# A change to a kernel

A Trainium2 kernel in Tile for eight cores. Each change is traced through the code before it is run; then its result is given, and at the end why.

## The inputs

From the reference program:

~~~python
kernel_name = 'mk_cond_resid_d2_seqx_r4_352840'
~~~

The reference program's inputs, by name, type and shape, before any split over the cores:

~~~text
x: bfloat16 [4, 512, 512]
fside_BxSx1_0: bfloat16 [4, 512, 1]
cond_2048: bfloat16 [4, 512]
L1_cond_ada_w: bfloat16 [512, 3072]
L1_cond_ada_b: bfloat16 [3072]
L1_cond_qkv_w: bfloat16 [512, 6144]
L1_cond_qkv_b: bfloat16 [6144]
L1_cond_out_w: bfloat16 [2048, 512]
L1_cond_out_b: bfloat16 [512]
L1_cond_ffn_w1: bfloat16 [512, 2048]
L1_cond_ffn_b1: bfloat16 [2048]
L1_cond_ffn_w2: bfloat16 [2048, 512]
L1_cond_ffn_b2: bfloat16 [512]
~~~

## The kernel

This version passes the check below.

~~~python
from concourse import mybir
import concourse.bass as bass
from concourse.libnrt import PhysicalAddress, logical_to_physical_core_id, get_dma_mask_from_physical
dt = mybir.dt
F32, BF, I32 = dt.float32, dt.bfloat16, dt.int32
A = mybir.AluOpType
ACT = mybir.ActivationFunctionType
X = mybir.AxisListType.X
POOL, SP, DVE, ACTE, PE = (getattr(mybir.EngineType, n) for n in ("Pool", "SP", "DVE", "Activation", "PE"))
H = 8
SCALE = 128.0 ** -0.5
BIG = -3.0e38
K_TOP = 5120.0
NK = 64
NT = 16
KUP = 45.0
HALF = 30.0
WARM1, WARM2 = 5, 9
GEL = 0.64
EST = 4.744 / 512.0 ** 3
def input_shard_spec():
    b = ("core_a", "core_b")
    return {
        "x": (b, None, None),
        "fside_BxSx1_0": (b, None, None),
        "cond_2048": (b, None),
        "L1_cond_out_w": ("hbm", None),
    }
def _peer(arm, r):
    lg = arm.logical - arm.logical % 8 + r
    ph = logical_to_physical_core_id(lg, arm.node_id_4, trn_type="TRN2")
    pa = PhysicalAddress.from_phys(ph)
    return dict(pid=pa.pnc, routing_id=pa.rid, dma_engine_mask=get_dma_mask_from_physical(arm.pa.phys, ph))
def kernel(tc, ins, outs):
    nc = tc.nc
    out = outs[0]
    ins = {k: t[tuple(slice(None) for _ in t.shape)] for k, t in ins.items()}
    from contextlib import ExitStack
    with ExitStack() as es:
        pool = es.enter_context(tc.sbuf_pool(name="sb", bufs=1))
        wk = es.enter_context(tc.sbuf_pool(name="wk", bufs=3))
        psS = es.enter_context(tc.psum_pool(name="psS", bufs=2))
        psT = es.enter_context(tc.psum_pool(name="psT", bufs=2))
        psO = es.enter_context(tc.psum_pool(name="psO", bufs=2))
        psQ = es.enter_context(tc.psum_pool(name="psQ", bufs=2))
        recv = pool.tile([128, 2, 512], BF, name="recv")
        al = pool.tile([128, 2, 8, 512], BF, name="al")
        xb = pool.tile([128, 4, 512], BF, name="xb")
        vec8 = pool.tile([16, 128], BF, name="vec8")
        vec = pool.tile([64, 128], BF, name="vec")
        rows = pool.tile([128, 4, 512], BF, name="rows")
        tb = pool.tile([128, 512], BF, name="tb")
        wada = pool.tile([128, 4, 3072], BF, name="wada")
        wqkv = pool.tile([128, 4, 3, 1024], BF, name="wqkv")
        wo = pool.tile([128, 8, 512], BF, name="wo")
        w1 = pool.tile([128, 4, 2048], BF, name="w1")
        w2 = pool.tile([128, 16, 512], BF, name="w2")
        x_in = ins["x"][0]
        fs = ins["fside_BxSx1_0"].flatten().rearrange("(j p) -> j p", p=128)
        qw = ins["L1_cond_qkv_w"].rearrange("(k p) (t n) -> p k t n", p=128, t=3)
        qb = ins["L1_cond_qkv_b"].rearrange("(t h p) -> t h p", t=3, p=128)
        ab = ins["L1_cond_ada_b"].rearrange("(r p) -> r p", p=128)
        wa = ins["L1_cond_ada_w"].rearrange("(k p) n -> p k n", p=128)
        for arm in tc.SwitchCoreId([SP], n=128):
            hf = arm.logical % 2
            o0, o1 = hf * 256, (1 - hf) * 256
            nc.sync.dma_start(out=xb[:, 0:2, :], in_=x_in[o0:o0 + 256].rearrange("(j p) m -> p j m", p=128))
            nc.sync.dma_start(out=xb[:, 2:4, :], in_=x_in[o1:o1 + 256].rearrange("(j p) m -> p j m", p=128))
            nc.sync.dma_start(out=vec8[0:2, :], in_=fs[hf * 2:hf * 2 + 2])
            nc.sync.dma_start(out=vec8[2:4, :], in_=fs[2 - hf * 2:4 - hf * 2])
            nc.sync.dma_start(out=vec8[4:8, :], in_=ins["cond_2048"].flatten().rearrange("(j p) -> j p", p=128))
            nc.sync.dma_start(out=vec8[8:16, :], in_=ab[0:8])
            nc.sync.dma_start(out=tb[:], in_=ins["cond_2048"][0].partition_broadcast(128))
            nc.sync.dma_start(out=wada[:, :, 0:1024], in_=wa[:, :, 0:1024])
            for t in (2, 0, 1):
                nc.sync.dma_start(out=wqkv[:, :, t, :], in_=qw[:, :, t, hf * 1024:hf * 1024 + 1024])
            for t in (0, 2):
                nc.sync.dma_start(out=vec[t * 8:t * 8 + 8, :], in_=qb[t, hf * 8:hf * 8 + 8])
            nc.sync.dma_start(out=vec[8:16, :], in_=ab[12:20])
            nc.sync.dma_start(out=vec[24:40, :], in_=ins["L1_cond_ffn_b1"].rearrange("(r p) -> r p", p=128))
            nc.sync.dma_start(out=wada[:, :, 1024:3072], in_=wa[:, :, 1024:3072])
            nc.sync.dma_start(out=rows[:, 0, :], in_=ab[8:12].flatten().partition_broadcast(128))
            nc.sync.dma_start(out=rows[:, 1, :], in_=ab[20:24].flatten().partition_broadcast(128))
            nc.sync.dma_start(out=rows[:, 2, :], in_=ins["L1_cond_out_b"].partition_broadcast(128))
            nc.sync.dma_start(out=rows[:, 3, :], in_=ins["L1_cond_ffn_b2"].partition_broadcast(128))
            nc.sync.dma_start(out=w2[:], in_=ins["L1_cond_ffn_w2"].rearrange("(k p) n -> p k n", p=128))
            nc.sync.dma_start(out=wo[:], in_=ins["L1_cond_out_w"].rearrange("(h p) n -> p h n", p=128))
            nc.sync.dma_start(out=w1[:], in_=ins["L1_cond_ffn_w1"].rearrange("(k p) n -> p k n", p=128))
        onesf = pool.tile([128, 128], F32, name="onesf")
        onesb = pool.tile([128, 128], BF, name="onesb")
        ident = pool.tile([128, 128], BF, name="ident")
        nc.vector.memset(onesb[:], 1.0)
        nc.vector.memset(onesf[:], 1.0)
        nc.gpsimd.affine_select(out=ident[:], in_=onesb[:], pattern=[[-1, 128]], compare_op=A.is_equal, fill=0.0, base=0, channel_multiplier=1)
        iot = pool.tile([128, NK], F32, name="iot")
        ioti = pool.tile([128, NK], I32, name="ioti")
        nc.gpsimd.iota(ioti[:], pattern=[[1, NK]], base=1, channel_multiplier=0)
        nc.gpsimd.tensor_copy(iot[:], ioti[:])
        cst = pool.tile([128, 4], F32, name="cst")
        nc.vector.memset(cst[:, 0:1], 1e-6)
        nc.vector.memset(cst[:, 1:2], -0.5)
        nc.vector.memset(cst[:, 2:3], K_TOP - 131072.0 - 0.5)
        nc.scalar.preload_act_table_set("natural_log_exp_and_others")
        wz = pool.tile([128, 512], BF, name="wz")
        nc.vector.memset(wz[:], 0.0)
        own = pool.tile([128, 2], F32, name="own")
        for arm in tc.SwitchCoreId([POOL], n=128):
            for h in range(2):
                nc.gpsimd.memset(own[:, h:h + 1], BIG if arm.logical % 2 == h else 0.0)
        ms = es.enter_context(ExitStack())
        ms.enter_context(tc.manual_schedule(engines={DVE, ACTE, PE}))
        sm = pool.tile([128, 44], F32, name="sm")
        Z, cn, nmx = sm[:, 0:4], sm[:, 4:8], sm[:, 8:12]
        (thb, tha, nthb, hi, ssum, ssum2, st, st2, hi2, Rk, base, m1, lo1, m2, tau, e1, e2, e3) = (sm[:, i:i + 1] for i in range(12, 30))
        abst = sm[:, 30:32]
        ss = sm[:, 36:39]
        dum = psS.tile([128, 512], F32, name="dum", tag="s")
        def keep_warm(n):
            for _ in range(n):
                nc.tensor.matmul(dum[:], ident[:], wz[:], start=True, stop=True)
        pv = psO.tile([128, 16], BF, name="pv", tag="o")
        sf = pool.tile([128, 16], F32, name="sf")
        v8 = pool.tile([128, 4], BF, name="v8")
        condT = v8[:]
        E = pool.tile([128, 4, 512], F32, name="E", tag="t0")
        adj = pool.tile([128, 4, 512], F32, name="adj", tag="t1")
        kk = pool.tile([128, 2, 4, 512], BF, name="kk", tag="t4")
        mk = pool.tile([128, 2, 4, 512], BF, name="mk", tag="t5")
        z = pool.tile([128, 4, 512], F32, name="z", tag="t6")
        mh = pool.tile([128, 2, 2, 256], BF, name="mh")
        mq = pool.tile([128, 2, 2, 128], BF, name="mq")
        nm0 = pool.tile([128, 4], F32, name="nm0")
        th = pool.tile([128, 1], F32, name="th")
        G = pool.tile([128, NK], F32, name="G")
        def rowmax(g):
            J = slice(2 * g, 2 * g + 2)
            nc.vector.tensor_tensor(mh[:, g], xb[:, J, 0:256], xb[:, J, 256:512], A.max)
            nc.vector.tensor_tensor(mq[:, g], mh[:, g, :, 0:128], mh[:, g, :, 128:256], A.max)
            nc.vector.tensor_reduce(nmx[:, J], mq[:, g], X, A.max, negate=True)
            for j in (2 * g, 2 * g + 1):
                nc.scalar.activation(E[:, j, :], xb[:, j, :], ACT.Exp, bias=nmx[:, j:j + 1], accum_out=Z[:, j:j + 1])
        def adjrow(j):
            nc.vector.scalar_tensor_tensor(adj[:, j, :], E[:, j, :], cn[:, j:j + 1], tb[:], A.mult, A.mult)
        pcol = psO.tile([128, 1], F32, name="pcol", tag="o")
        def count(j):
            nc.vector.tensor_scalar(mk[:, 0, j, :], adj[:, j, :], th[:], None, A.is_ge)
            for c in range(4):
                nc.tensor.matmul(pcol[:], mk[:, 0, j, c * 128:c * 128 + 128], onesb[:, 0:1], start=(j + c == 0), stop=(j + c == 6))
        def mean0(j):
            xc = wk.tile([128, 512], BF, name="xc", tag="p")
            nc.scalar.activation(xc[:], xb[:, j, :], ACT.Copy, scale=-1.0 / 512, accum_out=nm0[:, j:j + 1])
        rowmax(0)
        nc.tensor.transpose(pv[:], vec8[:], ident[0:16, 0:16])
        nc.vector.tensor_copy(sf[:], pv[:])
        nc.vector.tensor_copy(v8[:], sf[:, 4:8])
        nc.vector.tensor_reduce(abst, sf[:, 0:8].rearrange("p (a b) -> p a b", a=2), X, A.add, apply_absolute_value=True)
        pe = psO.tile([128, 2], F32, name="pe", tag="o")
        nc.tensor.matmul(pe[:], onesf[:], abst, start=True, stop=True)
        rowmax(1)
        for arm in tc.SwitchCoreId([POOL], n=128):
            for j in range(4):
                c = ((j + 2 * (arm.logical % 2)) % 4) * 128
                nc.gpsimd.affine_select(out=E[:, j, c:c + 128], in_=E[:, j, c:c + 128], pattern=[[-1, 128]], compare_op=A.not_equal, fill=0.0, base=0, channel_multiplier=1)
        nc.gpsimd.tensor_tensor(E[:, 3, :], E[:, 3, :], tb[:], A.mult)
        nc.vector.reciprocal(cn[:, 0:2], Z[:, 0:2])
        nc.vector.tensor_tensor(cn[:, 0:2], cn[:, 0:2], sf[:, 0:2], A.mult)
        adjrow(0)
        nc.vector.reciprocal(cn[:, 2:4], Z[:, 2:4])
        adjrow(1)
        nc.vector.tensor_tensor(cn[:, 2:4], cn[:, 2:4], sf[:, 2:4], A.mult)
        pes = sm[:, 32:34]
        nc.vector.tensor_copy(pes, pe[:])
        adjrow(2)
        nc.vector.tensor_scalar(th[:], pes[:, 0:1], pes[:, 1:2], EST, A.mult, A.mult)
        mean0(0)
        nc.scalar.activation(adj[:, 3, :], E[:, 3, :], ACT.Copy, scale=cn[:, 3:4])
        nc.gpsimd.tensor_scalar(thb, th[:], GEL / K_TOP, None, A.mult)
        nc.gpsimd.tensor_scalar(tha, th[:], 1.0 - (K_TOP - KUP) * GEL / K_TOP, None, A.mult)
        nc.gpsimd.tensor_scalar(nthb, thb, -1.0, None, A.mult)
        nc.gpsimd.tensor_scalar(st, thb, 2.0 * HALF / NK, None, A.mult)
        nc.gpsimd.tensor_scalar(st2, st, 1.0 / NK, None, A.mult)
        nc.gpsimd.tensor_scalar(G[:], iot[:], st, None, A.mult)
        ada = pool.tile([128, 16], F32, name="ada")
        pas = pool.tile([128, 16], F32, name="pas")
        shb = pool.tile([128, 8], BF, name="shb")
        def cond_cols(i0):
            pa = psS.tile([128, 8], F32, name="pa", tag="s")
            for i in range(8):
                col = (i + i0 * 3 // 2) * 128
                for k in range(4):
                    nc.tensor.matmul(pa[:, i:i + 1], wada[:, k, col:col + 128], condT[:, k:k + 1], start=(k == 0), stop=(k == 3))
            return pa
        pa0 = cond_cols(0)
        nc.scalar.activation(pas[:, 0:8], pa0[:], ACT.Copy)
        nc.gpsimd.tensor_tensor(ada[:, 0:8], pas[:, 0:8], sf[:, 8:16], A.add)
        nc.gpsimd.tensor_scalar(ada[:, 4:8], ada[:, 4:8], 1.0, None, A.add)
        nc.gpsimd.tensor_copy(shb[:, 0:4], ada[:, 0:4])
        count(0)
        count(1)
        count(2)
        count(3)
        for j in range(1, 4):
            mean0(j)
        ccol = pool.tile([128, 1], BF, name="ccol")
        nc.vector.tensor_copy(ccol[:], pcol[:])
        pc = psO.tile([128, 1], F32, name="pc", tag="o")
        nc.tensor.matmul(pc[:], onesb[:], ccol[:], start=True, stop=True)
        nc.vector.tensor_scalar(hi, pc[:], thb, tha, A.mult, A.add)
        pbq = psT.tile([128, 16], F32, name="pbq", tag="t")
        pbs = pool.tile([128, 16], F32, name="pbs")
        def shifted(t, o):
            for h in range(8):
                for k in range(4):
                    nc.tensor.matmul(pbq[:, o + h:o + h + 1], wqkv[:, k, t, h * 128:h * 128 + 128], shb[:, k:k + 1], start=(k == 0), stop=(k == 3))
        shifted(2, 8)
        keep_warm(WARM1)
        for i, J in enumerate((slice(3, 4), slice(2, 3), slice(0, 2))):
            nc.scalar.activation(kk[:, 1, J, :], adj[:, J, :], ACT.Sign, scale=-1.0, bias=hi, accum_out=ss[:, i:i + 1])
        c24 = pool.tile([128, 24], F32, name="c24")
        c8 = pool.tile([128, 8], F32, name="c8")
        nc.vector.scalar_tensor_tensor(z[:, 0:2, :], adj[:, 0:2, :], hi, adj[:, 0:2, :], A.is_lt, A.mult)
        for j in (3, 2):
            nc.gpsimd.tensor_tensor(z[:, j, :], kk[:, 1, j, :], adj[:, j, :], A.mult)
        nc.gpsimd.tensor_scalar(hi2, thb, -(HALF + 0.5), hi, A.mult, A.add)
        nc.vector.max(c24[:, 0:8], z[:, 0:2, :])
        nc.vector.max(c24[:, 8:16], z[:, 3, :])
        nc.vector.max(c24[:, 16:24], z[:, 2, :])
        nc.vector.max(c8[:], c24[:])
        T = pool.tile([128, 2, NK], F32, name="T")
        cmp = pool.tile([128, 2, 8, NK], BF, name="cmp")
        pf = psO.tile([128, 1], F32, name="pf", tag="o")
        for i in range(3):
            nc.tensor.matmul(pf[:], onesf[:], ss[:, i:i + 1], start=(i == 0), stop=(i == 2))
        nc.scalar.activation(Rk, pf[:], ACT.Identity, scale=0.5, bias=cst[:, 2:3])
        nc.scalar.activation(base, Rk, ACT.Identity, scale=nthb, bias=hi2)
        nc.scalar.activation(T[:, 0, :], G[:], ACT.Identity, bias=base)
        nc.gpsimd.tensor_scalar(e1, Rk, 0.0, None, A.is_lt)
        nc.gpsimd.tensor_scalar(e2, hi, 0.0, None, A.is_le)
        nc.gpsimd.tensor_tensor(e2, e1, e2, A.add)
        shifted(0, 0)
        nc.scalar.activation(pbs[:], pbq[:], ACT.Copy)
        for k in range(4):
            nc.scalar.activation(wqkv[:, k, 2, :], wqkv[:, k, 2, :], ACT.Copy, scale=ada[:, 4 + k:5 + k])
        bad8 = pool.tile([128, 1], BF, name="bad8")
        badi = pool.tile([128, 1], I32, name="badi")
        pb8 = psQ.tile([128, 1], F32, name="pb8", tag="q")
        for rd, (mm, nlo, stp, off) in enumerate(((m1, lo1, st, base), (m2, tau, st2, lo1))):
            pk = psO.tile([128, NK], F32, name="pk", tag="o")
            nc.vector.tensor_tensor(cmp[:, rd], T[:, rd, :].unsqueeze(1).to_broadcast([128, 8, NK]), c8[:].unsqueeze(2).to_broadcast([128, 8, NK]), A.is_le)
            for i in range(8):
                nc.tensor.matmul(pk[:], onesb[:], cmp[:, rd, i, :], start=(i == 0), stop=(i == 7))
            for k in (2 * rd, 2 * rd + 1):
                nc.vector.tensor_scalar(wqkv[:, k, 0, :], wqkv[:, k, 0, :], ada[:, 4 + k:5 + k], None, A.mult)
            if rd == 1:
                nc.vector.tensor_scalar(e3, m1, 0.5, e2, A.is_lt, A.add)
                nc.vector.tensor_tensor(bad8[:], c8[:, 7:8], lo1, A.is_ge)
                nc.tensor.matmul(pb8[:], onesb[:], bad8[:], start=True, stop=True)
            jk = wk.tile([128, NK], BF, name="jk", tag="jk")
            nc.vector.tensor_scalar(jk[:], pk[:], Rk, None, A.is_ge, A.add, accum_out=mm)
            nc.vector.tensor_scalar(nlo, mm, stp, off, A.mult, A.add)
            if rd == 0:
                nc.vector.tensor_scalar(T[:, 1, :], iot[:], st2, lo1, A.mult, A.add)
        nc.vector.tensor_scalar(badi[:], pb8[:], e3, 0.5, A.add, A.is_gt)
        for k in range(4):
            nc.gpsimd.tensor_scalar(wqkv[:, k, 1, :], wqkv[:, k, 1, :], ada[:, 4 + k:5 + k], 1.0, A.mult, A.mult)
        keep_warm(WARM2)
        xp = pool.tile([128, 4, 512], F32, name="xp")
        lnw = pool.tile([128, 4, 8], F32, name="lnw")
        def mask(j):
            nc.vector.scalar_tensor_tensor(xp[:, j, :], adj[:, j, :], tau, xb[:, j, :], A.is_ge, A.add, accum_out=lnw[:, j, 0:1])
        mask(0)
        rv = nc.values_load(badi[0:1, 0:1], engines=[DVE], min_val=0, max_val=1)
        xw = pool.tile([128, 4, 32], F32, name="xw")
        wv = pool.tile([128, 8], F32, name="wv")
        with tc.If(rv), tc.tile_critical(name="slow_topk"):
            V, D = nc.vector, nc.vector.drain
            lo_, t_, s_ = (wv[:, i:i + 1] for i in range(3))
            xa, xt, xg, xx = (xw[:, i, :] for i in range(4))
            dneg = z[:, 0, 0:256].rearrange("p (h c) -> p h c", h=2)
            def quads(op):
                D()
                V.transpose(xt, xa)
                D()
                V.tensor_reduce(t_, xt, X, op)
                D()
                for q in range(4):
                    V.tensor_copy(xg[0:32, q:q + 1], wv[32 * q:32 * q + 32, 1:2])
                D()
                V.tensor_reduce(wv[0:32, 1:2], xg[0:32, 0:4], X, op)
                D()
            def spread(n, op, dst):
                V.tensor_copy(xt[0:32, :], wv[0:32, 1:2].to_broadcast([32, 32]))
                D()
                V.transpose(xx[0:32, :], xt[0:32, :])
                D()
                V.tensor_reduce(wv[0:32, 3:4], xx[0:32, 0:n], X, op)
                D()
                for q in range(4):
                    V.tensor_copy(wv[32 * q:32 * q + 32, dst:dst + 1], wv[0:32, 3:4])
                D()
            V.memset(xw[:], 0.0)
            D()
            for h in range(2):
                V.tensor_scalar(dneg[:, h, :], ident[:], own[:, h:h + 1], None, A.mult)
            V.tensor_reduce(xa[:, 0:1], adj[:].rearrange("p a b -> p (a b)"), X, A.max, apply_absolute_value=True)
            quads(A.max)
            spread(32, A.max, 4)
            for h in range(2):
                for j in range(4):
                    c = ((j + 2 * h) % 4) * 128
                    V.tensor_tensor(adj[:, j, c:c + 128], adj[:, j, c:c + 128], dneg[:, h, :], A.add)
                D()
            V.tensor_scalar(lo_, wv[:, 4:5], -1.0, None, A.mult)
            V.tensor_scalar(s_, wv[:, 4:5], 2.001 / NT, None, A.mult)
            D()
            with V.Fori(0, 9):
                V.tensor_scalar(T[:, 0, 0:NT], iot[:, 0:NT], 1.0, s_, A.subtract, A.mult)
                D()
                V.tensor_scalar(T[:, 0, 0:NT], T[:, 0, 0:NT], lo_, None, A.add)
                D()
                for k in range(NT):
                    V.tensor_scalar(mk[:, k % 2], adj[:], T[:, 0, k:k + 1], None, A.is_ge, A.add, accum_out=xa[:, k:k + 1])
                    if k % 2:
                        D()
                quads(A.add)
                V.tensor_scalar(wv[0:32, 1:2], wv[0:32, 1:2], K_TOP, None, A.is_ge)
                D()
                spread(NT, A.add, 5)
                V.tensor_scalar(wv[:, 5:6], wv[:, 5:6], 1.0, s_, A.subtract, A.mult)
                D()
                V.tensor_tensor(lo_, lo_, wv[:, 5:6], A.add)
                V.tensor_scalar(s_, s_, 1.0 / NT, None, A.mult)
                D()
            V.tensor_copy(tau, lo_)
            D()
            mask(0)
        def biases():
            pv2 = psT.tile([128, 40], BF, name="pv2", tag="t")
            nc.tensor.transpose(pv2[:], vec[0:40, :], ident[0:40, 0:40])
            nc.scalar.activation(bias[:], pv2[:], ACT.Copy)
            nc.gpsimd.tensor_tensor(bias[:, 0:8], bias[:, 0:8], pbs[:, 0:8], A.add)
            nc.gpsimd.tensor_tensor(bias[:, 16:24], bias[:, 16:24], pbs[:, 8:16], A.add)
        bias = pool.tile([128, 40], F32, name="bias")
        gate = pool.tile([128, 2, 512], BF, name="gate")
        gb = pool.tile([128, 2, 512], F32, name="gb")
        condB = pool.tile([128, 4, 128], BF, name="condB")
        nc.gpsimd.tensor_copy(condB[:], condT.unsqueeze(2).to_broadcast([128, 4, 128]))
        def gates():
            for g in range(2):
                pg = psQ.tile([128, 512], F32, name="pg", tag="q")
                for k in range(4):
                    nc.tensor.matmul(pg[:], condB[:, k, :], wada[:, k, 1024 + g * 1536:1536 + g * 1536], start=(k == 0), stop=(k == 3))
                nc.vector.tensor_tensor(gate[:, g, :], pg[:], rows[:, g, :], A.add)
                nc.gpsimd.tensor_tensor(gb[:, g, :], rows[:, 2 + g, :], gate[:, g, :], A.mult)
        def fold2(h):
            nc.vector.tensor_tensor(w2[:, h, :], w2[:, h, :], gate[:, 1, :], A.mult)
        x1T = pool.tile([128, 4, 512], BF, name="x1T", tag="t3")
        v = pool.tile([128, 4, 1024], BF, name="v", tag="t4")
        def stats(j):
            L = [lnw[:, j, i:i + 1] for i in range(8)]
            sq = wk.tile([128, 512], BF, name="sq", tag="p")
            nc.scalar.activation(sq[:], xp[:, j, :], ACT.Square, bias=nm0[:, j:j + 1], accum_out=L[1])
            nc.gpsimd.tensor_scalar(L[2], L[0], 1.0 / 512, None, A.mult)
            nc.vector.tensor_scalar(L[3], L[0], 1.0 / 512, nm0[:, j:j + 1], A.mult, A.add)
            nc.vector.scalar_tensor_tensor(L[4], L[3], L[3], cst[:, 0:1], A.mult, A.subtract, reverse1=True)
            nc.scalar.activation(L[5], L[1], ACT.Ln, scale=1.0 / 512, bias=L[4])
            nc.scalar.activation(L[6], L[5], ACT.Exp, scale=-0.5)
        def xhat(j):
            xh = wk.tile([128, 512], BF, name="xh", tag="xh")
            nc.vector.tensor_scalar(xh[:], xp[:, j, :], lnw[:, j, 2:3], lnw[:, j, 6:7], A.subtract, A.mult)
            pt = psT.tile([128, 4, 128], BF, name="pt", tag="t")
            for k in range(4):
                nc.tensor.transpose(pt[:, k, :], xh[:, k * 128:k * 128 + 128], ident[:])
            return pt
        def evac(j, pt):
            nc.vector.tensor_copy(x1T[:, :, j * 128:j * 128 + 128], pt[:])
        def values(j):
            for g in range(2):
                pq = psQ.tile([128, 512], F32, name="pq", tag="q")
                for k in range(4):
                    nc.tensor.matmul(pq[:], x1T[:, k, j * 128:j * 128 + 128], wqkv[:, k, 2, g * 512:g * 512 + 512], start=(k == 0), stop=(k == 3))
                if g and j > 1:
                    nc.vector.tensor_copy(v[:, j, g * 512:g * 512 + 512], pq[:])
                else:
                    nc.scalar.activation(v[:, j, g * 512:g * 512 + 512], pq[:], ACT.Copy)
        stats(0)
        mask(1)
        stats(1)
        p0 = xhat(0)
        mask(2)
        stats(2)
        evac(0, p0)
        p1 = xhat(1)
        mask(3)
        stats(3)
        values(0)
        evac(1, p1)
        p2 = xhat(2)
        values(1)
        evac(2, p2)
        p3 = xhat(3)
        values(2)
        evac(3, p3)
        values(3)
        ms.close()
        biases()
        qT = pool.tile([128, H, 512], BF, name="qT", tag="t6")
        kT = pool.tile([128, H, 512], BF, name="kT", tag="t5")
        aT = pool.tile([128, H, 512], BF, name="aT", tag="t1")
        def qk(h):
            for t, dst in ((0, qT), (1, kT)):
                pq = psQ.tile([128, 512], F32, name="pq", tag="q")
                for k in range(4):
                    nc.tensor.matmul(pq[:], wqkv[:, k, t, h * 128:h * 128 + 128], x1T[:, k, :], start=(k == 0), stop=(k == 3))
                if t == 0:
                    nc.scalar.activation(dst[:, h, :], pq[:], ACT.Identity, bias=bias[:, h:h + 1])
                else:
                    nc.scalar.activation(dst[:, h, :], pq[:], ACT.Copy, scale=SCALE)
        def attn(j, h):
            s = psS.tile([128, 512], F32, name="s", tag="s")
            nc.tensor.matmul(s[:], qT[:, h, j * 128:j * 128 + 128], kT[:, h, :], start=True, stop=True)
            nm = wk.tile([128, 3], F32, name="nm", tag="nm")
            nc.vector.tensor_reduce(nm[:, 0:1], s[:], X, A.max, negate=True)
            p = wk.tile([128, 512], BF, name="p", tag="p")
            nc.scalar.activation(p[:], s[:], ACT.Exp, bias=nm[:, 0:1], accum_out=nm[:, 1:2])
            nc.vector.reciprocal(nm[:, 2:3], nm[:, 1:2])
            pn = wk.tile([128, 512], BF, name="pn", tag="pn")
            nc.gpsimd.tensor_scalar(pn[:], p[:], nm[:, 2:3], 1.0, A.mult, A.mult)
            pt = psT.tile([128, 4, 128], BF, name="ptp", tag="t")
            for c in range(4):
                nc.tensor.transpose(pt[:, c, :], pn[:, c * 128:c * 128 + 128], ident[:])
            pT = wk.tile([128, 4, 128], BF, name="pT", tag="pT")
            nc.vector.tensor_copy(pT[:], pt[:])
            o = psO.tile([128, 128], F32, name="o", tag="o")
            for c in range(4):
                nc.tensor.matmul(o[:], v[:, c, h * 128:h * 128 + 128], pT[:, c, :], start=(c == 0), stop=(c == 3))
            nc.scalar.activation(aT[:, h, j * 128:j * 128 + 128], o[:], ACT.Identity, bias=bias[:, 16 + h:17 + h])
        cc = es.enter_context(tc.collective(replica_groups=[list(range(8))], shared_outs=[recv[:], al[:]], sems=5))
        snd = pool.tile([128, 2, 512], BF, name="snd")
        xs = pool.tile([128, 2, 512], F32, name="xs")
        xr = pool.tile([128, 2, 512], F32, name="xr")
        qk(0)
        pa1 = cond_cols(8)
        nc.scalar.activation(pas[:, 8:16], pa1[:], ACT.Copy)
        nc.gpsimd.tensor_tensor(ada[:, 8:16], pas[:, 8:16], bias[:, 8:16], A.add)
        nc.gpsimd.tensor_scalar(ada[:, 12:16], ada[:, 12:16], 1.0, None, A.add)
        gates()
        for j in range(2):
            nc.gpsimd.tensor_tensor(xs[:, j, :], xp[:, j, :], gb[:, 0, :], A.add)
            nc.gpsimd.tensor_tensor(xr[:, j, :], xp[:, j, :], gb[:, 1, :], A.add)
            nc.gpsimd.tensor_scalar(nm0[:, j:j + 1], lnw[:, j, 2:3], -1.0, None, A.mult)
        for h in range(H):
            if h + 1 < H:
                qk(h + 1)
            for j in (2, 3, 0, 1):
                attn(j, h)
            nc.vector.tensor_tensor(wo[:, h, :], wo[:, h, :], gate[:, 0, :], A.mult)
            if 0 < h < 7:
                fold2(h - 1)
        for j in range(2):
            po = psQ.tile([128, 512], F32, name="po", tag="q")
            for h in range(H):
                nc.tensor.matmul(po[:], aT[:, h, 256 + j * 128:384 + j * 128], wo[:, h, :], start=(h == 0), stop=(h == 7))
            if j:
                nc.vector.tensor_copy(snd[:, j, :], po[:])
            else:
                nc.scalar.activation(snd[:, j, :], po[:], ACT.Copy)
            for arm in tc.SwitchCoreId([POOL], n=128):
                pr = _peer(arm, (arm.logical % 8) ^ 1)
                cc.remote_dma(recv[:, j, :], snd[:, j, :], remote_sem=cc.sems[4 * j], **pr)
        for j in range(2):
            cc.wait_inc(cc.sems[4 * j], 16, acquire=[recv[:, j, :]])
        late = pool.tile([128, 2, 1024], BF, name="late", tag="t5")
        x2T = late[:, 0, :].rearrange("p (k t) -> p k t", k=4)
        y = late[:, 1, :].rearrange("p (j m) -> p j m", j=2)
        x2 = pool.tile([128, 2, 512], F32, name="x2", tag="t3")
        hT = pool.tile([128, 16, 256], BF, name="hT", tag="t0")
        mv = pool.tile([128, 2, 8], F32, name="mv")
        def own_out(j):
            po = psQ.tile([128, 512], F32, name="po2", tag="q")
            for h in range(H):
                nc.tensor.matmul(po[:], aT[:, h, j * 128:j * 128 + 128], wo[:, h, :], start=(h == 0), stop=False)
            nc.tensor.matmul(po[:], ident[:], recv[:, j, :], start=False, stop=True)
            return po
        def post_sum(j, po):
            L = [mv[:, j, i:i + 1] for i in range(8)]
            nc.vector.scalar_tensor_tensor(x2[:, j, :], po[:], 1.0, xs[:, j, :], A.mult, A.add, accum_out=L[0])
            sq = wk.tile([128, 512], BF, name="sq2", tag="p")
            nc.scalar.activation(sq[:], x2[:, j, :], ACT.Square, bias=nm0[:, j:j + 1], accum_out=L[1])
            nc.vector.tensor_scalar(L[2], L[0], 1.0 / 512, None, A.mult)
            nc.vector.tensor_scalar(L[3], L[0], 1.0 / 512, nm0[:, j:j + 1], A.mult, A.add)
            nc.vector.scalar_tensor_tensor(L[4], L[3], L[3], cst[:, 0:1], A.mult, A.subtract, reverse1=True)
        def post_var(j):
            L = [mv[:, j, i:i + 1] for i in range(8)]
            nc.vector.tensor_scalar(L[5], L[1], 1.0 / 512, L[4], A.mult, A.add)
            nc.gpsimd.tensor_tensor(L[6], L[5], cst[:, 1:2], A.pow)
        def post_hat(j):
            L = [mv[:, j, i:i + 1] for i in range(8)]
            xh = wk.tile([128, 512], BF, name="xg", tag="xh")
            nc.vector.tensor_scalar(xh[:], x2[:, j, :], L[2], L[6], A.subtract, A.mult)
            return xh
        def post_t(j, xh):
            pt = psT.tile([128, 4, 128], BF, name="pt2", tag="t")
            for k in range(4):
                nc.tensor.transpose(pt[:, k, :], xh[:, k * 128:k * 128 + 128], ident[:])
            for k in range(4):
                dst = x2T[:, k, j * 128:j * 128 + 128]
                sc, sh = ada[:, 12 + k:13 + k], ada[:, 8 + k:9 + k]
                if k % 2:
                    nc.scalar.activation(dst, pt[:, k, :], ACT.Identity, scale=sc, bias=sh)
                else:
                    nc.vector.tensor_scalar(dst, pt[:, k, :], sc, sh, A.mult, A.add)
        def ffn1(j, g0, g1):
            for f in range(g0 * 4, g1 * 4, 4):
                ph = psS.tile([128, 4, 128], F32, name="ph", tag="s")
                for i in range(4):
                    for k in range(4):
                        nc.tensor.matmul(ph[:, i, :], w1[:, k, (f + i) * 128:(f + i) * 128 + 128], x2T[:, k, j * 128:j * 128 + 128], start=(k == 0), stop=(k == 3))
                for i in range(4):
                    nc.scalar.activation(hT[:, f + i, j * 128:j * 128 + 128], ph[:, i, :], ACT.Gelu, bias=bias[:, 24 + f + i:25 + f + i])
        outr = out[:, :, :].flatten().rearrange("(r j p m) -> p j r m", r=8, j=2, p=128)
        def send(i, j, c0, c1):
            for arm in tc.SwitchCoreId([POOL], n=128):
                r = arm.logical % 8
                base = arm.logical - r
                if r:
                    cc.remote_dma(al[:, j, r, c0:c1], y[:, j, c0:c1], remote_sem=cc.sems[1 + i], **_peer(arm, 0))
        def store(i, j, c0, c1):
            for arm in tc.SwitchCoreId([POOL], n=128):
                r = arm.logical % 8
                base = arm.logical - r
                if r == 0:
                    n = 0
                    me = logical_to_physical_core_id(base, arm.node_id_4, trn_type="TRN2")
                    for q in range(1, 8):
                        ph = logical_to_physical_core_id(base + q, arm.node_id_4, trn_type="TRN2")
                        n += bin(get_dma_mask_from_physical(ph, me)).count("1")
                    cc.wait_inc(cc.sems[1 + i], n, acquire=[al[:, j, :, c0:c1]])
            for arm in tc.SwitchCoreId([SP], n=128):
                if arm.logical % 8 == 0:
                    nc.sync.dma_start(out=outr[:, j, 0, c0:c1], in_=y[:, j, c0:c1])
                    nc.sync.dma_start(out=outr[:, j, 1:8, c0:c1], in_=al[:, j, 1:8, c0:c1])
        def ffn2(j, c0, c1):
            py = psQ.tile([128, c1 - c0], F32, name="py", tag="q")
            for f in range(16):
                nc.tensor.matmul(py[:], hT[:, f, j * 128:j * 128 + 128], w2[:, f, c0:c1], start=(f == 0), stop=(f == 15))
            nc.vector.tensor_tensor(y[:, j, c0:c1], py[:], xs[:, j, c0:c1], A.add)
        ms = es.enter_context(ExitStack())
        ms.enter_context(tc.manual_schedule(engines={DVE, ACTE, PE}))
        nc.scalar.activation(mv[:, 0, 7:8], aT[:, 7, 255:256], ACT.Gelu)
        p0 = own_out(0)
        p1 = own_out(1)
        for h in range(6, 10):
            fold2(h)
        post_sum(0, p0)
        fold2(10)
        post_var(0)
        fold2(11)
        h0 = post_hat(0)
        post_sum(1, p1)
        post_t(0, h0)
        post_var(1)
        ffn1(0, 0, 1)
        h1 = post_hat(1)
        post_t(1, h1)
        for j in range(2):
            nc.gpsimd.tensor_tensor(xs[:, j, :], xr[:, j, :], x2[:, j, :], A.add)
        for h in range(12, 16):
            fold2(h)
        ffn1(0, 1, 4)
        ffn1(1, 0, 4)
        ffn2(0, 0, 512)
        send(0, 0, 0, 512)
        store(0, 0, 0, 512)
        ffn2(1, 0, 256)
        send(1, 1, 0, 256)
        ffn2(1, 256, 512)
        ms.close()
        send(2, 1, 256, 512)
        store(1, 1, 0, 256)
        store(2, 1, 256, 512)
~~~

## The check

Each version is built for the chip and then run in the instruction-level simulator with its race detector on. The run must end, and the outputs must be finite and agree with the reference within bounds. A version can fail by a data race, a semaphore race, a deadlock, NaN or inf, wrong values, a read of memory that it has not written, or a refusal by the build. The simulator fills memory that was never written with NaN and refuses most reads of bytes that still belong to an earlier tile. Tile gives a tile its slot at its first write; tiles of one tag take their slots in the order in which the code first writes them, while other ready work may be reordered; a deadlock over slots is found when the kernel is built.

## Change 1, to the kernel above

~~~diff
--- before.py
+++ after.py
@@ -39,8 +39,8 @@
     with ExitStack() as es:
         pool = es.enter_context(tc.sbuf_pool(name="sb", bufs=1))
         wk = es.enter_context(tc.sbuf_pool(name="wk", bufs=3))
-        psS = es.enter_context(tc.psum_pool(name="psS", bufs=2))
-        psT = es.enter_context(tc.psum_pool(name="psT", bufs=2))
+        psS = es.enter_context(tc.psum_pool(name="psS", bufs=3))
+        psT = es.enter_context(tc.psum_pool(name="psT", bufs=1))
         psO = es.enter_context(tc.psum_pool(name="psO", bufs=2))
         psQ = es.enter_context(tc.psum_pool(name="psQ", bufs=2))
         recv = pool.tile([128, 2, 512], BF, name="recv")
@@ -118,6 +118,7 @@
         def keep_warm(n):
             for _ in range(n):
                 nc.tensor.matmul(dum[:], ident[:], wz[:], start=True, stop=True)
+        tps = psT.tile([128, 2, 4, 128], BF, name="tps", tag="t")
         pv = psO.tile([128, 16], BF, name="pv", tag="o")
         sf = pool.tile([128, 16], F32, name="sf")
         v8 = pool.tile([128, 4], BF, name="v8")
@@ -206,7 +207,7 @@
         pc = psO.tile([128, 1], F32, name="pc", tag="o")
         nc.tensor.matmul(pc[:], onesb[:], ccol[:], start=True, stop=True)
         nc.vector.tensor_scalar(hi, pc[:], thb, tha, A.mult, A.add)
-        pbq = psT.tile([128, 16], F32, name="pbq", tag="t")
+        pbq = psS.tile([128, 16], F32, name="pbq", tag="s")
         pbs = pool.tile([128, 16], F32, name="pbs")
         def shifted(t, o):
             for h in range(8):
@@ -335,7 +336,7 @@
             D()
             mask(0)
         def biases():
-            pv2 = psT.tile([128, 40], BF, name="pv2", tag="t")
+            pv2 = psO.tile([128, 40], BF, name="pv2", tag="o")
             nc.tensor.transpose(pv2[:], vec[0:40, :], ident[0:40, 0:40])
             nc.scalar.activation(bias[:], pv2[:], ACT.Copy)
             nc.gpsimd.tensor_tensor(bias[:, 0:8], bias[:, 0:8], pbs[:, 0:8], A.add)
@@ -368,12 +369,12 @@
         def xhat(j):
             xh = wk.tile([128, 512], BF, name="xh", tag="xh")
             nc.vector.tensor_scalar(xh[:], xp[:, j, :], lnw[:, j, 2:3], lnw[:, j, 6:7], A.subtract, A.mult)
-            pt = psT.tile([128, 4, 128], BF, name="pt", tag="t")
+            pt = tps[:, j % 2]
             for k in range(4):
                 nc.tensor.transpose(pt[:, k, :], xh[:, k * 128:k * 128 + 128], ident[:])
             return pt
         def evac(j, pt):
-            nc.vector.tensor_copy(x1T[:, :, j * 128:j * 128 + 128], pt[:])
+            nc.vector.tensor_copy(x1T[:, :, j * 128:j * 128 + 128], pt)
         def values(j):
             for g in range(2):
                 pq = psQ.tile([128, 512], F32, name="pq", tag="q")
@@ -402,72 +403,147 @@
         values(2)
         evac(3, p3)
         values(3)
-        ms.close()
         biases()
         qT = pool.tile([128, H, 512], BF, name="qT", tag="t6")
         kT = pool.tile([128, H, 512], BF, name="kT", tag="t5")
         aT = pool.tile([128, H, 512], BF, name="aT", tag="t1")
-        def qk(h):
-            for t, dst in ((0, qT), (1, kT)):
-                pq = psQ.tile([128, 512], F32, name="pq", tag="q")
-                for k in range(4):
-                    nc.tensor.matmul(pq[:], wqkv[:, k, t, h * 128:h * 128 + 128], x1T[:, k, :], start=(k == 0), stop=(k == 3))
-                if t == 0:
-                    nc.scalar.activation(dst[:, h, :], pq[:], ACT.Identity, bias=bias[:, h:h + 1])
-                else:
-                    nc.scalar.activation(dst[:, h, :], pq[:], ACT.Copy, scale=SCALE)
-        def attn(j, h):
-            s = psS.tile([128, 512], F32, name="s", tag="s")
-            nc.tensor.matmul(s[:], qT[:, h, j * 128:j * 128 + 128], kT[:, h, :], start=True, stop=True)
-            nm = wk.tile([128, 3], F32, name="nm", tag="nm")
-            nc.vector.tensor_reduce(nm[:, 0:1], s[:], X, A.max, negate=True)
+        pend = {}
+        def qk(h, t, k0, k1):
+            if k0 == 0:
+                pend[t] = psQ.tile([128, 512], F32, name="pq", tag="q")
+            pq = pend[t]
+            for k in range(k0, k1):
+                nc.tensor.matmul(pq[:], wqkv[:, k, t, h * 128:h * 128 + 128], x1T[:, k, :], start=(k == 0), stop=(k == 3))
+        def qk_evac(h, t):
+            if t == 0:
+                nc.scalar.activation(qT[:, h, :], pend[t][:], ACT.Identity, bias=bias[:, h:h + 1])
+            else:
+                nc.scalar.activation(kT[:, h, :], pend[t][:], ACT.Copy, scale=SCALE)
+        ORDER = [(h, j) for h in range(H) for j in (2, 3, 0, 1)]
+        N = len(ORDER)
+        sps, pts, pTs, nms, ps_, pns, os_ = {}, {}, {}, {}, {}, {}, {}
+        def score(i):
+            h, j = ORDER[i]
+            sps[i] = psS.tile([128, 512], F32, name="s", tag="s")
+            nc.tensor.matmul(sps[i][:], qT[:, h, j * 128:j * 128 + 128], kT[:, h, :], start=True, stop=True)
+        def smax(i):
+            nms[i] = wk.tile([128, 3], F32, name="nm", tag="nm")
+            nc.vector.tensor_reduce(nms[i][:, 0:1], sps[i][:], X, A.max, negate=True)
+        def sexp(i):
             p = wk.tile([128, 512], BF, name="p", tag="p")
-            nc.scalar.activation(p[:], s[:], ACT.Exp, bias=nm[:, 0:1], accum_out=nm[:, 1:2])
-            nc.vector.reciprocal(nm[:, 2:3], nm[:, 1:2])
-            pn = wk.tile([128, 512], BF, name="pn", tag="pn")
-            nc.gpsimd.tensor_scalar(pn[:], p[:], nm[:, 2:3], 1.0, A.mult, A.mult)
-            pt = psT.tile([128, 4, 128], BF, name="ptp", tag="t")
+            nc.scalar.activation(p[:], sps[i][:], ACT.Exp, bias=nms[i][:, 0:1], accum_out=nms[i][:, 1:2])
+            pns[i] = wk.tile([128, 512], BF, name="pn", tag="pn")
+            ps_[i] = p
+        def norm(i):
+            nc.vector.reciprocal(nms[i][:, 2:3], nms[i][:, 1:2])
+            nc.gpsimd.tensor_scalar(pns[i][:], ps_[i][:], nms[i][:, 2:3], 1.0, A.mult, A.mult)
+        def trans(i):
+            pts[i] = tps[:, i % 2]
             for c in range(4):
-                nc.tensor.transpose(pt[:, c, :], pn[:, c * 128:c * 128 + 128], ident[:])
-            pT = wk.tile([128, 4, 128], BF, name="pT", tag="pT")
-            nc.vector.tensor_copy(pT[:], pt[:])
-            o = psO.tile([128, 128], F32, name="o", tag="o")
+                nc.tensor.transpose(pts[i][:, c, :], pns[i][:, c * 128:c * 128 + 128], ident[:])
+        def tevac(i):
+            pTs[i] = wk.tile([128, 4, 128], BF, name="pT", tag="pT")
+            nc.vector.tensor_copy(pTs[i][:], pts[i])
+        def av(i):
+            h, j = ORDER[i]
+            os_[i] = psO.tile([128, 128], F32, name="o", tag="o")
             for c in range(4):
-                nc.tensor.matmul(o[:], v[:, c, h * 128:h * 128 + 128], pT[:, c, :], start=(c == 0), stop=(c == 3))
-            nc.scalar.activation(aT[:, h, j * 128:j * 128 + 128], o[:], ACT.Identity, bias=bias[:, 16 + h:17 + h])
+                nc.tensor.matmul(os_[i][:], v[:, c, h * 128:h * 128 + 128], pTs[i][:, c, :], start=(c == 0), stop=(c == 3))
+        def oevac(i):
+            h, j = ORDER[i]
+            nc.scalar.activation(aT[:, h, j * 128:j * 128 + 128], os_[i][:], ACT.Identity, bias=bias[:, 16 + h:17 + h])
         cc = es.enter_context(tc.collective(replica_groups=[list(range(8))], shared_outs=[recv[:], al[:]], sems=5))
         snd = pool.tile([128, 2, 512], BF, name="snd")
         xs = pool.tile([128, 2, 512], F32, name="xs")
         xr = pool.tile([128, 2, 512], F32, name="xr")
-        qk(0)
+        def wide(slot):
+            n = slot - 2
+            if n % 2 or not 0 <= n < 24:
+                return
+            n //= 2
+            c = slice((n % 2) * 256, (n % 2) * 256 + 256)
+            n //= 2
+            g, j = n // 3, n % 3 - 1
+            if j < 0:
+                nc.gpsimd.tensor_tensor(gb[:, g, c], rows[:, 2 + g, c], gate[:, g, c], A.mult)
+            else:
+                nc.gpsimd.tensor_tensor((xr if g else xs)[:, j, c], xp[:, j, c], gb[:, g, c], A.add)
+        outp = {}
+        def out_part(name, tile, h0, h1, last):
+            if h0 == 0:
+                outp[name] = psQ.tile([128, 512], F32, name=name, tag="q")
+            for h in range(h0, h1):
+                nc.tensor.matmul(outp[name][:], aT[:, h, tile * 128:tile * 128 + 128], wo[:, h, :], start=(h == 0), stop=(last and h == 7))
+        def exchange(j):
+            if j:
+                nc.vector.tensor_copy(snd[:, j, :], outp["po%d" % (2 + j)][:])
+            else:
+                nc.scalar.activation(snd[:, j, :], outp["po%d" % (2 + j)][:], ACT.Copy)
+            for arm in tc.SwitchCoreId([POOL], n=128):
+                pr = _peer(arm, (arm.logical % 8) ^ 1)
+                cc.remote_dma(recv[:, j, :], snd[:, j, :], remote_sem=cc.sems[4 * j], **pr)
+        qk(0, 0, 0, 4)
+        qk_evac(0, 0)
+        qk(0, 1, 0, 4)
+        qk_evac(0, 1)
         pa1 = cond_cols(8)
         nc.scalar.activation(pas[:, 8:16], pa1[:], ACT.Copy)
         nc.gpsimd.tensor_tensor(ada[:, 8:16], pas[:, 8:16], bias[:, 8:16], A.add)
         nc.gpsimd.tensor_scalar(ada[:, 12:16], ada[:, 12:16], 1.0, None, A.add)
+        for j in range(2):
+            nc.gpsimd.tensor_scalar(nm0[:, j:j + 1], lnw[:, j, 2:3], -1.0, None, A.mult)
+        score(0)
+        smax(0)
+        sexp(0)
+        qk(1, 0, 0, 4)
+        qk_evac(1, 0)
+        score(1)
+        smax(1)
+        sexp(1)
+        norm(0)
         gates()
-        for j in range(2):
-            nc.gpsimd.tensor_tensor(xs[:, j, :], xp[:, j, :], gb[:, 0, :], A.add)
-            nc.gpsimd.tensor_tensor(xr[:, j, :], xp[:, j, :], gb[:, 1, :], A.add)
-            nc.gpsimd.tensor_scalar(nm0[:, j:j + 1], lnw[:, j, 2:3], -1.0, None, A.mult)
-        for h in range(H):
-            if h + 1 < H:
-                qk(h + 1)
-            for j in (2, 3, 0, 1):
-                attn(j, h)
-            nc.vector.tensor_tensor(wo[:, h, :], wo[:, h, :], gate[:, 0, :], A.mult)
-            if 0 < h < 7:
-                fold2(h - 1)
-        for j in range(2):
-            po = psQ.tile([128, 512], F32, name="po", tag="q")
-            for h in range(H):
-                nc.tensor.matmul(po[:], aT[:, h, 256 + j * 128:384 + j * 128], wo[:, h, :], start=(h == 0), stop=(h == 7))
-            if j:
-                nc.vector.tensor_copy(snd[:, j, :], po[:])
-            else:
-                nc.scalar.activation(snd[:, j, :], po[:], ACT.Copy)
-            for arm in tc.SwitchCoreId([POOL], n=128):
-                pr = _peer(arm, (arm.logical % 8) ^ 1)
-                cc.remote_dma(recv[:, j, :], snd[:, j, :], remote_sem=cc.sems[4 * j], **pr)
+        score(2)
+        smax(2)
+        sexp(2)
+        norm(1)
+        qk(1, 1, 0, 2)
+        out_jobs = [("po2", 2, 0, 2), ("po2", 2, 2, 4), ("po2", 2, 4, 7), ("po3", 3, 0, 2), ("po3", 3, 2, 5), ("po2", 2, 7, 8, "po3", 3, 5, 7), ("po3", 3, 7, 8)]
+        for s in range(N + 1):
+            if s + 3 < N:
+                score(s + 3)
+            if s + 2 < N:
+                norm(s + 2)
+            if s + 3 < N:
+                smax(s + 3)
+            if s < N:
+                trans(s)
+                tevac(s)
+            if s >= 1:
+                av(s - 1)
+            pc_ = s + 3
+            done = pc_ - 1
+            if done // 4 + 1 < H and done % 2 == 1 and done > 1:
+                qk_evac(done // 4 + 1, (done % 4) // 2)
+            if s >= 1:
+                oevac(s - 1)
+            if s + 3 < N:
+                sexp(s + 3)
+            if pc_ // 4 + 1 < H:
+                qk(pc_ // 4 + 1, (pc_ % 4) // 2, (pc_ % 2) * 2, (pc_ % 2) * 2 + 2)
+            elif s >= 25 and s - 25 < len(out_jobs):
+                jb = out_jobs[s - 25]
+                for a in range(0, len(jb), 4):
+                    out_part(jb[a], jb[a + 1], jb[a + 2], jb[a + 3], True)
+                if s == 30:
+                    exchange(0)
+                if s == 31:
+                    exchange(1)
+            h = s // 4
+            if s % 4 == 1 and h < H:
+                nc.vector.tensor_tensor(wo[:, h, :], wo[:, h, :], gate[:, 0, :], A.mult)
+            if s % 4 == 3 and h < 7:
+                fold2(h)
+            wide(s)
         for j in range(2):
             cc.wait_inc(cc.sems[4 * j], 16, acquire=[recv[:, j, :]])
         late = pool.tile([128, 2, 1024], BF, name="late", tag="t5")
@@ -476,12 +552,6 @@
         x2 = pool.tile([128, 2, 512], F32, name="x2", tag="t3")
         hT = pool.tile([128, 16, 256], BF, name="hT", tag="t0")
         mv = pool.tile([128, 2, 8], F32, name="mv")
-        def own_out(j):
-            po = psQ.tile([128, 512], F32, name="po2", tag="q")
-            for h in range(H):
-                nc.tensor.matmul(po[:], aT[:, h, j * 128:j * 128 + 128], wo[:, h, :], start=(h == 0), stop=False)
-            nc.tensor.matmul(po[:], ident[:], recv[:, j, :], start=False, stop=True)
-            return po
         def post_sum(j, po):
             L = [mv[:, j, i:i + 1] for i in range(8)]
             nc.vector.scalar_tensor_tensor(x2[:, j, :], po[:], 1.0, xs[:, j, :], A.mult, A.add, accum_out=L[0])
@@ -500,7 +570,7 @@
             nc.vector.tensor_scalar(xh[:], x2[:, j, :], L[2], L[6], A.subtract, A.mult)
             return xh
         def post_t(j, xh):
-            pt = psT.tile([128, 4, 128], BF, name="pt2", tag="t")
+            pt = tps[:, j % 2]
             for k in range(4):
                 nc.tensor.transpose(pt[:, k, :], xh[:, k * 128:k * 128 + 128], ident[:])
             for k in range(4):
@@ -545,12 +615,13 @@
             for f in range(16):
                 nc.tensor.matmul(py[:], hT[:, f, j * 128:j * 128 + 128], w2[:, f, c0:c1], start=(f == 0), stop=(f == 15))
             nc.vector.tensor_tensor(y[:, j, c0:c1], py[:], xs[:, j, c0:c1], A.add)
-        ms = es.enter_context(ExitStack())
-        ms.enter_context(tc.manual_schedule(engines={DVE, ACTE, PE}))
         nc.scalar.activation(mv[:, 0, 7:8], aT[:, 7, 255:256], ACT.Gelu)
-        p0 = own_out(0)
-        p1 = own_out(1)
-        for h in range(6, 10):
+        for j in range(2):
+            out_part("po%d" % j, j, 0, 8, False)
+        for j in range(2):
+            nc.tensor.matmul(outp["po%d" % j][:], ident[:], recv[:, j, :], start=False, stop=True)
+        p0, p1 = outp["po0"], outp["po1"]
+        for h in range(7, 10):
             fold2(h)
         post_sum(0, p0)
         fold2(10)
~~~

### Trace

1. The diff, hunk by hunk.
   - Pools: psS goes from 2 to 3 buffers, psT from 2 to 1.
   - `tps` [128,2,4,128] BF is added in psT.
   - `pbq` moves to psS tag "s", and `pv2` to psO tag "o".
   - `xhat`, `evac` and later `post_t` use `tps[:, j % 2]`.
   - The first `ms.close()` and the second manual schedule are dropped, so attention is now in manual order on DVE, ACT and PE.
   - `qk`/`attn` become `qk`, `qk_evac`, `score`, `smax`, `sexp`, `norm`, `trans`, `tevac`, `av`, `oevac`, run by a loop over s = 0..32. Buffers touched: `qT` (t6), `kT` (t5), `aT` (t1), psS "s", psO "o", psQ "q", wk tags.
   - `wide` spreads the `gb`/`xs`/`xr` work; `out_part` and `exchange` move the output projection and sends inside the loop (sems 0 and 4).
   - The tail uses `out_part` for po0/po1, and `fold2` starts at 7.

2. PSUM size. 3 + 1 + 2 + 2 = 8 banks. `tps` holds 2·4·128·2 = 2048 bytes per partition, exactly one 2 KiB bank. It fits.

3. Do the two halves of `tps` collide? PE transposes into one half while DVE may be copying the other, in one bank. The Trainium skill's PSUM page says that collisions count by bank and quadrant, not by address. Both halves belong to one tile, and same-bank accesses by two engines within a tensor are serialized, so this costs overlap, not correctness. A 2-byte transpose never accumulates, so bit clearing across the halves harms nothing.

4. `pbq` in psS. First writes under tag "s" run `pa` (`cond_cols(0)`), `pbq` (`shifted(2, 8)`), `dum` (`keep_warm(WARM1)`): three tiles, three slots. `pa` is released after `pas`, `pbq` after `pbs`, `dum` after WARM2. The next tile is `pa1`, after all of these. `pv2` in psO follows the `pk` tiles, whose last reads precede it. No cycle.

5. wk rings of three. `norm(s + 2)` comes before `trans(s)`, so `pn` s, s+1 and s+2 are live: three. `smax(s + 3)` follows `norm(s + 2)`, and its `nm` slot comes from s, already consumed. `sexp(s + 3)` reuses the `p` slot of s, read by `norm(s)` two trips earlier. `pT` s reuses s−3, consumed by `av(s - 3)` at trip s−2. These close.

6. psQ slots. Before the loop the two `pg` tiles are evacuated inside `gates()`, then `qk(1, 1, 0, 2)` opens `pend[1]`. Trip 0 completes that group. At s=25 the last `pend` is evacuated before po2 opens; po3 opens at s=28, so both slots are po2 and po3. `exchange(0)` at s=30 and `exchange(1)` at s=31 read them, before po0 and po1 are first written. No deadlock.

7. Output operands. po2 with head 7 runs at s=30; `oevac(28)` ran at s=29 and `wo[:, 7]` was scaled at s=29. po3 with head 7 runs at s=31; `oevac(29)` ran at s=30. Heads 4..6 of po2 at s=27 need `oevac(24)` (s=25) and `wo[:, 6]` (s=25). All are in order.

8. `qT` and `kT` against `score`: is each head evacuated before its first score? `score(i)` reads `qT[:, h, ...]` and `kT[:, h, :]`. Before the loop: `qk_evac(0, 0)`, `qk_evac(0, 1)`, `qk_evac(1, 0)`. So `kT[:, 0]`, `qT[:, 0]` and `qT[:, 1]` are written; `kT[:, 1]` is not.
   - s=0: `score(3)` is head 0, correct. pc_=3, done=2; `done % 2 == 1` is false, so no evacuation. Then `qk(1, 1, 2, 4)` finishes the group in PSUM.
   - s=1: the first statement is `score(s + 3)` = `score(4)`, `ORDER[4]` = (1, 2). It reads `kT[:, 1, :]`. Only later in the same trip, with pc_=4 and done=3, does `qk_evac(done // 4 + 1, (done % 4) // 2)` = `qk_evac(1, 1)` write `kT[:, 1, :]`.

   The read therefore precedes the only write in code order. Could a dependency put the write first? No: dependencies follow the traced order, so the later ACT write becomes a write-after-read and waits for the matmul. PE and ACT are under manual schedule, which fixes each engine's own order and does not put the write first.

9. A middle and a last head. s=5: `score(8)` reads head 2, and `qk_evac(2, 1)` follows with done=7. s=25: `score(28)` reads head 7, and `qk_evac(7, 1)` follows with done=27. The K half of every head from 1 to 7 is late by one position; the Q half is on time (done=5 at s=3 for head 2).

10. What is in `kT[:, 1, :]` at that read? `kT` takes tag t5's only slot at `qk_evac(0, 1)`, which writes just head 0. The slot's former owner is `mk` [128,2,4,512] BF, 8 KiB, the same size. Head 1's bytes are those of `mk[:, 0, 1, :]`, written by `count(1)`. Under the name `kT` nobody has written them, so they still belong to an earlier tile, and the check refuses such a read. The values would also be comparison bits rather than keys, but the refused read comes before any comparison of outputs.

11. Remaining places. `wide` covers n = 0..22 even: `gb` halves, then `xs`, for g=0, and `gb` halves, then `xr`, for g=1, all by s=24. `gates()` also writes `gb`, the same values, in order. `fold2` runs 0..6 in the loop and 7..15 after: each once. `recv` is waited on before the ident matmuls. These close.

12. Weighing. Pools, slots and exchange hold together. The read of `kT[:, 1, :]` by `score(4)` before `qk_evac(1, 1)` is certain on every schedule and on every core, and it is met early in attention. The dependency order is consistent, so it is neither a race nor a cycle. The forecast is a read of bytes that the tile has not written.

Verdict before the run: it reads memory that it has not written, or goes out of bounds (chance of passing: 4 in 100).

### Result

The version read memory that it had not written, or went out of bounds.

~~~text
concourse.bass_interp.WorkerFailure: Worker process crashed during simulation: 1 (exit code 1), 2 (exit code 1), 3 (exit code 1), 4 (exit code 1), 5 (exit code 1), 6 (exit code 1), 7 (exit code 1), 8 (exit code 1)
Worker 1 raised RuntimeError: Attempt to read data for sbuf tensor kT_4381 (id: 75) accessed memory that's potentially conflicting with
- mk_3355 (line 129, id: 32)
(The other workers' errors are in this exception's `raised`, and on stderr.)
~~~

## Trying a fix

Step 8 found this fault, and step 10 named its former owner: the message's `kT_4381` is `kT`, and `mk_3355` is `mk`, which held tag t5's slot. Moving the evacuation above `score(s + 3)` supplies every late K half that step 9 lists.

~~~diff
--- before.py
+++ after.py
@@ -510,4 +510,8 @@
         out_jobs = [("po2", 2, 0, 2), ("po2", 2, 2, 4), ("po2", 2, 4, 7), ("po3", 3, 0, 2), ("po3", 3, 2, 5), ("po2", 2, 7, 8, "po3", 3, 5, 7), ("po3", 3, 7, 8)]
         for s in range(N + 1):
+            pc_ = s + 3
+            done = pc_ - 1
+            if done // 4 + 1 < H and done % 2 == 1 and done > 1:
+                qk_evac(done // 4 + 1, (done % 4) // 2)
             if s + 3 < N:
                 score(s + 3)
@@ -521,8 +525,4 @@
             if s >= 1:
                 av(s - 1)
-            pc_ = s + 3
-            done = pc_ - 1
-            if done // 4 + 1 < H and done % 2 == 1 and done > 1:
-                qk_evac(done // 4 + 1, (done % 4) // 2)
             if s >= 1:
                 oevac(s - 1)
~~~

Each K group ends one trip before its evacuation, at s=0 for head 1 and s=24 for head 7, so the moved ACT copy waits only for earlier matmuls and `score` then reads written bytes. No tile is added, and psQ slots are freed before their reuse as before. The remaining risk is a fault the early crash hid, in the exchange or the tail; the slots and operand orders there recount cleanly. Chance of passing: 89 in 100.

The patched version passed the check.

The run confirms that evacuating before `score(s + 3)` closes the fault, and that nothing behind it fails the check; the patched version was not run on a chip. The patch cures the fault and keeps the whole change. At s=1, 5, ..., 25 PE now holds in order at `score` until ACT's K copy of that trip is done. By the code, moving `score(s + 3)` and `smax(s + 3)` below the evacuation would also serve (not run).

## Why change 1 failed

The rule, from the check's text: the simulator refuses most reads of bytes that still belong to an earlier tile. Before the change each `qk(h + 1)` wrote both halves of a head ahead of that head's first `attn`, so code order alone protected the read.

By the code a chip would be harmed (not run): the matmul of `score(4)` would take `is_ge` results as keys.

The trace in hindsight. The forecast was right. Step 8 decided it, step 9 recounts correctly for the later heads, and step 10 named the tile whose bytes were read. The result confirms what step 10 states, that the checker refuses this read. The patched version keeps the pools, `tps` and the exchange of steps 2 to 7, so their closing agrees with its pass in the simulator, which settles nothing for a chip.

To carry over. When a loop is software-pipelined with a prologue, compare, for each prefetched slice, the trip and the place within the trip of its evacuation with those of its first read, beginning with the first trips; neither the dependencies, which follow the traced order, nor manual order moves a later write ahead of a read.
